# A change to a kernel

A Trainium2 kernel in raw Bass. Each change is traced through the code before it is run; then its result is given, and at the end why.

## The inputs

From the reference program:

~~~python
kernel_name = 'mk_early_fusion_d1_tok_img512_r4_6033d2'
~~~

The reference program's inputs, by name, type and shape:

~~~text
x: float32 [64, 3, 224, 224]
txt: float32 [64, 128, 128]
L0_tok_W: float32 [128, 2352]
L0_tok_b: float32 [128]
L0_tok_class_token: float32 [1, 128]
L0_tok_pos_embed: float32 [65, 128]
L0_attn_W_qkv: float32 [128, 256]
L0_attn_gn_qkv_scale: float32 [256]
L0_attn_gn_qkv_bias: float32 [256]
L0_attn_rel_emb: float32 [32, 511]
L0_attn_gn_out_scale: float32 [128]
L0_attn_gn_out_bias: float32 [128]
L0_ffn_Wg: float32 [128, 8]
L0_ffn_W1: float32 [8, 128, 512]
L0_ffn_b1: float32 [8, 512]
L0_ffn_W2: float32 [8, 512, 128]
L0_ffn_b2: float32 [8, 128]
~~~

## The kernel

This version passes the check below. Parts that the changes do not touch are left out, as marked.

~~~python
from contextlib import ExitStack
import concourse.bass as bass
from concourse import mybir
F32 = mybir.dt.float32
F32R = mybir.dt.float32r
BF16 = mybir.dt.bfloat16
ACT = mybir.ActivationFunctionType
ALU = mybir.AluOpType
AX = mybir.AxisListType.X
P = 128
B, C_IN, IMG = 64, 3, 224
NP_, PATCH = 8, 28
NPATCH = NP_ * NP_
ROWS = C_IN * PATCH
TXT = 128
L = 1 + NPATCH + TXT
PAIRS = B // 2
T2 = 2 * L
H, HD, DK = 8, 16, 8
BH = 2 * H
OCT = 25
LP = 8 * OCT
RW = 2 * L - 1
GRP = 4
NG = (OCT + GRP - 1) // GRP
JC = [(0, 128), (128, L - 128)]
E, FF = 8, 512
NF = E * FF // P
RING = 8
LAG = 4
SUM_LAG = 2
GT = [(0, 97), (97, 97), (194, 96), (290, 96)]
GW = 97
GO = [0, GW, 2 * GW, 3 * GW]
LN_EPS, GN_EPS = 1e-5, 1e-4
NB0 = 2
XT = 4
NT0 = B // NB0
QS0 = PATCH // 4
NTOK = NB0 * NPATCH
X_ALL = 16 * C_IN * NB0
EMBED_FIRST = 9
TOK0 = 6
CO = {}
_at = 0
for _n, _w in (("ident", P), ("ones", P), ("cen", P), ("g8", P), ("g4", P), ("head", 2 * P), ("mask_h", H), ("mask_r", 8), ("mask_q", 8), ("place", HD + HD + HD)):
    CO[_n] = (_at, _w)
    _at += _w
NCONST = _at
EARLY = "st1 txt nb1 xt1 proj gmean gvar gaff nqk swap nv".split()
FIRST = ["cls", "clsv"] + EARLY
OUTPUT = "w2t ot otr ocopy".split()
SCHEDULE = (
    "qs0 ~grow ~w2t vt ~w2t am0 log0 am1 ~w2t qs1 log1 ~w2t qs2 am2 log2 qs3 log3 ~ot am3 log4 log5 ~hres ~bcast log6 log7 qs4 ~xin hkeep log8 log9 log10 ~otr log11 log12 txt tr0 ~a st1 tr1 ~a rel0 ~a tr2 rel1 nb1 tr3 inv rel2 tr4 rel3 tr5 rel4 ~ocopy tr6 xt1 rel5 ~a c rel6 proj pv0 rec0 gmean c pv1 rec1 gvar place0 place1 C gaff c omean c c C C nqk ovar C c C C oaff onorm C oh2 c swap mean2 C var2 nv top C c gate C C c c c c c c c gate2 c c"
).split()
STEPS = [s for s in SCHEDULE if s in ("~a", "~A")] + [s for s in SCHEDULE if s in ("c", "C")]
AHEAD = sum(s in ("~a", "~A") for s in STEPS)
BY_DVE = [f for f, s in enumerate(STEPS) if s in ("~A", "C")]
BY_POOL = [f for f, s in enumerate(STEPS) if s in ("~a", "c")]
assert len(STEPS) == NF and SCHEDULE.count("~w2t") == LAG and AHEAD <= LAG
assert all(f < NF - SUM_LAG for f in BY_DVE)
FILLS = (OCT + 1) // 2
QS = (0, 5, 10, 15, 20, OCT)
AM = (0, 7, 13, 19, OCT)
LOGS = 4
def piece_of(cuts, i):
    o = min(2 * i + 1, OCT - 1)
    return sum(o >= c for c in cuts[1:])
def is_first(t):
    return isinstance(t, int) and t == 0
def resident(nc, ctx):
    sb = lambda n, s: ctx.enter_context(nc.sbuf_tensor(n, s, F32))
    return dict(
        con=sb("con", [P, NCONST]),
        wq_z=sb("wq_z", [P, H * DK]),
        wk_z=sb("wk_z", [P, H * DK]),
        wv_s=sb("wv_s", [P, P]),
        vec=sb("vec", [P, 16]),
        pos_t=sb("pos_t", [P, P]),
        b_bc=sb("b_bc", [P, P]),
        wg_s=sb("wg_s", [P, E]),
        b1_s=sb("b1_s", [P, NF]),
        b2_s=sb("b2_s", [P, E]),
        rv=sb("rv", [P, (LP + P) * HD]),
        w2_s=sb("w2_s", [P, NF, P]),
        rw=sb("rw", [P, RW]),
        rv_in=ctx.enter_context(nc.semaphore("rv_in")),
        w2_in=ctx.enter_context(nc.semaphore("w2_in")),
        const_in=ctx.enter_context(nc.semaphore("const_in")))
N_CONST = 16 * (15 + 8)
def fused_block(nc, arr, tok_scratch, u_scratch, g_scratch, out, R):
    with ExitStack() as ctx:
        sb = lambda n, s, d=F32: ctx.enter_context(nc.sbuf_tensor(n, s, d))
        sem = lambda n: ctx.enter_context(nc.semaphore(n))
        txt, w1 = arr["txt"], arr["w1"]
        con, wq_z, wk_z, wv_s, vec, pos_t, b_bc, wg_s, b1_s, b2_s, rv, w2_s, rw = (
            R[n] for n in "con wq_z wk_z wv_s vec pos_t b_bc wg_s b1_s b2_s rv w2_s rw".split())
        K = {n: con[:, a:a + w] for n, (a, w) in CO.items()}
        ident, ones, g8, g4 = K["ident"], K["ones"], K["g8"], K["g4"]
        b2x2 = sb("b2x2", [P, 1])
        half = sb("half", [P, 4])
# ... lines 102 to 110 left out
        t2 = sb("t2", [P, 2 * LP])
        e2 = sb("e2", [P, 2 * LP])
        q_f, q_mix = (sb(n, [P, 7 * 32]) for n in ("q_f", "q_mix"))
        k_f, k_sw = (sb(n, [P, LP]) for n in ("k_f", "k_sw"))
        st, st_o = sb("st", [P, 4, 6]), sb("st_o", [P, 2, 6])
        mv, mv_o = sb("mv", [P, 4, 2]), sb("mv_o", [P, 2, 2])
        gst, gst_o = (sb(n, [P, 7, 4]) for n in ("gst", "gst_o"))
        a_rep = sb("a_rep", [P, BH, LP])
        mx = sb("mx", [P, 32])
        sm = sb("sm", [P, 2, 32])
        inv = sb("inv", [P, OCT, 8])
# ... lines 122 to 132 left out
        ratio = sb("ratio", [P, T2])
        hres = sb("hres", [P, T2])
        o_s = sb("o_s", [P, 4, P])
        arena = sb("arena", [P, 2 * RING * T2 + 3 * OCT * P + OCT * P // 2 + OCT * L])
        used = 0
        def part(n):
            nonlocal used
            used += n
            return arena[:, used - n:used]
        ring = part(2 * RING * T2)
        gelu1, gelu2 = (ring[:, i * RING * T2:(i + 1) * RING * T2].rearrange("p (f l) -> p f l", l=T2) for i in range(2))
        w1_st = [ring[:, i * 4 * FF:(i + 1) * 4 * FF] for i in range(2)]
        q_bd = part(OCT * P // 2).rearrange("p (o b r) -> p o b r", b=H, r=8)
        a_bd, *pr = (part(OCT * P).rearrange("p (o b r) -> p o b r", b=BH, r=8) for _ in range(3))
        lp = part(OCT * L).rearrange("p (o l) -> p o l", l=L)
        wm = lp[:, :, 0:P].rearrange("p o (b r) -> p o b r", r=8)
        wt = arena[:, 0:PATCH * P].rearrange("p (s c) -> p s c", c=P)
# ... lines 150 to 152 left out
        bank = [ctx.enter_context(nc.psum_tensor(f"bank{i}", [P, 512], F32)) for i in range(8)]
        zb, yb, lg, pv, misc = bank[0:2], bank[2], bank[3:5], bank[5:7], bank[7]
        lt = bank[3:7]
        LN = {"2": (pv[0], t1, t2, rs2)}
        names = """w1_in w1_hi_ready w1_split setup_dve setup_pool setup_act tok_in txt_t h_ready kbn kmv_done kve krstd knb xk_ready xk_t x1 cls_c cls_cc cls_sq cls_v cls_ve cls_rstd qk_ready v_ready
            bn mv_ready gmean gspread gvar gve grstd affine_part affine norm exchanged q_spread a_spread a_masked u_out log_ready max_done log_done
            vt v_copied tr_ready tr0_copied tr1_copied wm_done pv_done pv_ready inv_part inv_ready rec_done o_part obn omv omean ospread ovar ove orstd oaff_part oaffine
            onorm h2_ready logits top_done dl_ready e_ready e1_ready gap_ready p1_part p1_ready gates_t gate_rows g_out p1_bc e_bc rstd_t rstd_rows r_out
            xp_done ffn_in xh_done gtmp otmp rel_ready z_ready z2_done g_done hres_done h_kept pool_sum dve_sum w2_done ot_ready o_t os_ready out_done""".split()
        S = {n: sem(n) for n in names}
# ... lines 163 to 171 left out
        GS, GB, OS, OB, CL = vec[:, 0:4], vec[:, 4:8], vec[:, 8:9], vec[:, 9:10], vec[:, 11:12]
        V2 = lambda t: t[:, 0:T2]
        block = ctx.enter_context(nc.Block())
        def steps(slot, s0, s1):
            return xt[slot].rearrange("p (n s) -> p s n", s=PATCH)[:, s0:s1, :]
        def first_pair(i, attend):
            if EMBED_FIRST <= i < EMBED_FIRST + len(FIRST):
                attend(FIRST[i - EMBED_FIRST], 0)
        def embed_done(eng):
            eng.wait_ge(S["x_used"], 4 * NT0)
# ... lines 182 to 206 left out
        def turns(eng, attend, mlp, end, setup=lambda: None):
            embed_done(eng)
            turn(attend, mlp, end, None, None, 0, 1, setup)
            turn(attend, mlp, end, None, 0, 1, 2)
            with eng.Fori(0, PAIRS - 3) as k:
                turn(attend, mlp, end, k, k + 1, k + 2, k + 3)
            turn(attend, mlp, end, PAIRS - 3, PAIRS - 2, PAIRS - 1, None)
            turn(attend, mlp, end, PAIRS - 2, PAIRS - 1, None, None)
            turn(attend, mlp, end, PAIRS - 1, None, None, None)
        def sum_wait(eng, f, n):
            if f < 0 and is_first(n):
                return
            who, name = (BY_DVE, "dve_sum") if f % NF in BY_DVE else (BY_POOL, "pool_sum")
            eng.wait_ge(S[name], n * len(who) + who.index(f % NF) + 1 - (len(who) if f < 0 else 0))
        def ring_wait(eng, sem_, f, n):
            eng.wait_ge(sem_, n * NF + f + 1)
        @block.sync
        def _(sp):
            def tokens(t, spread_free=lambda: None):
                sp.dma_start(hk[:, 0, :], tok_scratch[bass.ds(t * P, P), :]).then_inc(S["tok_in"], 16)
                spread_free()
                sp.dma_start(hk[:, 1:3, :], txt[bass.ds(t * 2, 2), :, :].rearrange("b t c -> t b c")).then_inc(S["tok_in"], 16)
            def repeat(dst, row, done):
                sp.dma_start(dst, row[0:T2].unsqueeze(0).broadcast_to([P, T2])).then_inc(done, 16)
            def repeat_gates(t):
                sp.wait_ge(S["gate_rows"], t + 1)
                sp.dma_start(g_scratch[0:2, :].rearrange("g (k p) -> (g k) p", k=4), gate_row[:, :]).then_inc(S["g_out"], 16)
                if not is_first(t):
                    sp.wait_ge(S["ffn_in"], t * 2)
                sp.wait_ge(S["g_out"], t * 16 + 16)
                repeat(g_bc[:, 1, :], g_scratch[1, :], S["p1_bc"])
                repeat(g_bc[:, 0, :], g_scratch[0, :], S["e_bc"])
            def spread(t):
                sp.wait_ge(S["norm"], t * 4 + 2)
                for src, x in enumerate((k_f, q_f)):
                    sp.dma_start(u_scratch[src, :, :, :].rearrange("d b i -> b d i"), x[:, 0:LP]).then_inc(S["u_out"], 16)
                sp.wait_ge(S["u_out"], t * 32 + 32)
                sp.dma_start(a_rep[:, :, :], u_scratch[:, :, :, :].rearrange("s d b i -> (s d) (b i)").unsqueeze(1)
                             .broadcast_to([2 * DK, 8, BH * LP])).then_inc(S["a_spread"], 16)
            def store(n):
                sp.wait_ge(S["os_ready"], n * 2 + 4)
                for k, (a, w) in enumerate(GT):
                    sp.dma_start(out[bass.ds(n * T2 + a, w), :], o_s[0:w, k, :]).then_inc(S["out_done"], 16)
            def load(i):
                for b in range(NB0):
                    for c in range(C_IN):
                        src = arr["x"][i * NB0 + b, c, :, :].rearrange("(y r) w -> r y w", r=PATCH)
                        dst = xt[i % XT][c * PATCH:(c + 1) * PATCH, b * NP_ * IMG:(b + 1) * NP_ * IMG]
                        sp.dma_start(dst.rearrange("r (y w) -> r y w", w=IMG), src).then_inc(x_in[i % XT], 16)
# ... lines 256 to 302 left out
        def _(pe):
            mm = nc.tensor.matmul
            def w2_step(f, n):
                if f == 0:
                    pe.wait_ge(S["os_ready"], n * 2 + 2)
                    pe.wait_ge(S["w2_in"], 16)
                sum_wait(pe, f, n)
                mm(yb[:, 0:T2], w2_s[:, f, :], gelu1[:, f % RING, :], start=(f == 0), stop=(f == NF - 1)).then_inc(S["w2_done"], 1)
# ... lines 311 to 324 left out
            def end(s, n, f):
                if s == "w2t":
                    w2_step(f, n)
                elif s == "otr":
                    pe.wait_ge(S["ot_ready"], n + 1)
                    for k, (a, w) in enumerate(GT):
                        i = nc.tensor.transpose(yb[0:w, k * P:(k + 1) * P], osum[:, a:a + w], ident)
                    i.then_inc(S["o_t"], 1)
            def mean_of(t):
                pe.wait_ge(S["h2_ready"], t * 2 + 2)
                mm(LN["2"][0][:, 0:T2], K["cen"], h2[:, :], start=True, stop=True).then_inc(S["mean2"], 1)
            def var_of(t):
                ps, _, sq, _ = LN["2"]
                pe.wait_ge(S["square2"], t + 1)
                for i, a in enumerate(GO):
                    m = mm(ps[0:GW, i:i + 1], sq[:, a:a + GW], ones[:, 0:1], start=True, stop=True)
                m.then_inc(S["var2"], 1)
                for i, a in enumerate(GO):
                    m = mm(pv[1][0:GW, 8 * i:8 * i + 8], t1[:, a:a + GW], wg_s[:, :], start=True, stop=True)
                m.then_inc(S["logits"], 1)
            def turn_rows(x, done):
                for k in range(3):
                    i = nc.tensor.transpose(misc[:, k * P:(k + 1) * P], x[:, k, :], ident)
                i.then_inc(done, 1)
            def transpose_v(t):
                pe.wait_ge(S["norm"], t * 4 + 4)
                for b in range(2):
                    for c, (j0, jn) in enumerate(JC):
                        i = nc.tensor.transpose(misc[0:jn, (2 * b + c) * P:(2 * b + c + 1) * P],
                                                e2[:, b * L + j0:b * L + j0 + jn], ident)
                i.then_inc(S["vt"], 1)
            def attend(s, t):
# ... lines 357 to 390 left out
                elif s[:3] == "log":
                    n = int(s[3:])
                    both = range(n, min(n + 2, FILLS)) if n % 2 == 0 else ()
                    for i in both:
                        if i == 0 or piece_of(QS, i) > piece_of(QS, i - 1):
                            pe.wait_ge(S["q_spread"], t * (len(QS) - 1) + piece_of(QS, i) + 1)
                        if i == 0 or piece_of(AM, i) > piece_of(AM, i - 1):
                            pe.wait_ge(S["a_masked"], t * (len(AM) - 1) + piece_of(AM, i) + 1)
                        if i >= LOGS:
                            pe.wait_ge(S["log_done"], t * FILLS + i - LOGS + 1)
                        for k in range(2 if 2 * i + 1 < OCT else 1):
                            o = 2 * i + k
                            mm(lt[(i + 2) % LOGS][:, k * 256:k * 256 + L], a_bd[:, o, :, :], rw[:, 192 - 8 * o:192 - 8 * o + L], start=(k == 0), stop=False, skip_group_check=True)
                    for k in range(2):
                        for i in both:
                            for half in range(2):
                                rows = slice(64 * half, 64 * half + 64)
                                to = 64 * (half ^ (i % 2))
                                if 2 * i + k < OCT:
                                    m = mm(lt[(i + 2) % LOGS][to:to + 64, k * 256:k * 256 + L], q_bd[rows, 2 * i + k, :, :], (k_sw if i % 2 else k_f)[rows, 0:L],
                                           start=False, stop=True, skip_group_check=True, tile_position=(64 * half, to))
                                    if half == 1 and (k == 1 or 2 * i + 1 == OCT):
                                        m.then_inc(S["log_ready"], 1)
                elif s[:2] == "tr":
                    g = int(s[2])
                    octs = range(g * GRP, min(OCT, (g + 1) * GRP))
                    for c, (j0, jn) in enumerate(JC):
                        if g == 0:
                            pe.wait_ge(S["log_done"], t * FILLS + FILLS - 2 + c)
                        else:
                            pe.wait_ge(S[f"tr{c}_copied"], t * NG + g)
# ... lines 422 to 425 left out
                elif s in ("pv0", "pv1"):
# ... lines 427 to 432 left out
                    for e in range(2):
                        for c, (j0, jn) in enumerate(JC):
                            for j in range(H // 2):
                                hh = 2 * j + e
                                m = mm(pv[b][32 * j:32 * j + 32, 0:LP], v_pad[b][0:jn, c, hh, :],
                                       pr[c][0:jn, :, H * b + hh, :], start=False,
                                       stop=False, skip_group_check=True, tile_position=(0, 32 * j))
                    m.then_inc(S["pv_done"], 1)
                elif s[:3] == "rel":
# ... lines 442 to 451 left out
                    for o in octs:
                        for c, (j0, jn) in enumerate(JC):
                            w = (8 * o + (0 if c else P)) * HD
                            for half in range(2):
                                m = mm(pv[g % 2][64 * half:64 * half + 64, (o - octs[0]) * 64:(o - octs[0]) * 64 + 64],
                                       rv[0:jn, w + 64 * half:w + 64 * half + 64], pr[c][0:jn, o, :, 4 * half:4 * half + 4],
                                       start=(c == 0), stop=(c == 1), skip_group_check=True, tile_position=(0, 64 * half))
                    m.then_inc(S["rel_ready"], 1)
                elif s in ("place0", "place1"):
# ... lines 461 to 480 left out
            def embed(i):
                if i >= 2:
                    pe.wait_ge(S["tok_copied"], i - 1)
                for s in range(PATCH):
                    if s % QS0 == 0:
                        who, piece = divmod(s // QS0, 2)
                        pe.wait_ge(S[("act_packed", "dve_packed")[who]], 2 * i + piece + 1)
                    m = mm(zb[i % 2][:, 0:P], xs[:, s, :], wt[:, s, :], start=(s == 0), stop=(s == PATCH - 1))
                    if s % QS0 == QS0 - 1:
                        m.then_inc(S["x_used"], 1)
            def ready():
                pe.wait_ge(S["w1_split"], 2)
                pe.wait_ge(S["tok_copied"], NT0)
# ... lines 494 to 502 left out
        def _(dve):
            v = nc.vector
            def carry_wait(k):
                v.memset(wait_slot[:, k:k + 1], 0.0)
            def mlp(f, n):
                dve.wait_ge(S["z_ready"], n * NF + f + 1)
                sum_wait(dve, f - RING, n)
                v.tensor_tensor(gelu2[:, f % RING, :], zb[f % 2][:, 0:T2], ratio[:, :], ALU.mult).then_inc(S["z2_done"], 1)
                if f - SUM_LAG in BY_DVE:
                    k = (f - SUM_LAG) % RING
                    dve.wait_ge(S["g_done"], n * (2 * NF) + 2 * (f - SUM_LAG) + 2)
                    v.tensor_tensor(gelu1[:, k, :], gelu1[:, k, :], gelu2[:, k, :], ALU.add).then_inc(S["dve_sum"], 1)
            def end(s, n, _f):
                if s == "ot":
                    dve.wait_ge(S["w2_done"], n * NF + NF + RING)
                    dve.wait_ge(S["hres_done"], n + 1)
                    v.tensor_tensor(osum[:, :], yb[:, 0:T2], hres[:, :], ALU.add).then_inc(S["ot_ready"], 1)
                elif s == "ocopy":
                    dve.wait_ge(S["o_t"], n + 1)
                    dve.wait_ge(S["out_done"], n * 64 + 64)
                    v.tensor_copy(o_s[0:GW, 0:2, :], yb[0:GW, 0:2 * P].rearrange("p (k c) -> p k c", k=2)).then_inc(S["os_ready"], 1)
                    v.tensor_copy(o_s[0:96, 2:4, :], yb[0:96, 2 * P:4 * P].rearrange("p (k c) -> p k c", k=2)).then_inc(S["os_ready"], 1)
            def center(t):
                ps, delta, sq, rs = LN["2"]
                dve.wait_ge(S["mean2"], t + 1)
                v.tensor_copy(V2(delta), ps[:, 0:T2]).then_inc(S["delta2"], 1)
                dve.wait_ge(S["delta2"], t + 1)
                v.tensor_tensor(sq[:, 0:4 * GW], delta[:, 0:4 * GW], delta[:, 0:4 * GW], ALU.mult).then_inc(S["square2"], 1)
            def from_rows(dst, done):
                v.tensor_copy(dst[:, :, 1:1 + NPATCH], misc[:, 0:P].rearrange("p (b l) -> p b l", b=2)).then_inc(done, 1)
                v.tensor_copy(dst[:, :, 1 + NPATCH:], misc[:, P:3 * P].rearrange("p (b l) -> p b l", b=2)).then_inc(done, 1)
            def group_spread(m, stats, gs, psum, ready, tmp, done, t):
                gm, dm, d2, spread = (gs[:, i, 0:m] for i in range(4))
                dve.wait_ge(ready, t + 1)
                v.tensor_copy(gm, psum)
                v.tensor_tensor(dm, stats[:, 0:m, 0], psum, ALU.subtract).then_inc(tmp, 1)
                dve.wait_ge(tmp, t * 2 + 1)
                v.tensor_tensor(d2, dm, dm, ALU.mult).then_inc(tmp, 1)
                dve.wait_ge(tmp, t * 2 + 2)
                v.tensor_tensor(spread, d2, stats[:, 0:m, 1], ALU.add).then_inc(done, 1)
            def group_affine(m, gs, rstd, part, done, scale, bias, t):
                gm, _, d2, _, rs, sc, bi = (gs[:, i, 0:m] for i in range(7))
                dve.wait_ge(rstd, t + 1)
                v.tensor_tensor(sc, scale, rs, ALU.mult).then_inc(part, 1)
                dve.wait_ge(part, t * 2 + 1)
                v.tensor_tensor(d2, gm, sc, ALU.mult).then_inc(part, 1)
                dve.wait_ge(part, t * 2 + 2)
                v.tensor_tensor(bi, bias, d2, ALU.subtract).then_inc(done, 1)
            def inverse_out(b, t):
                dve.wait_ge(S["pv_done"], t * 2 + b + 1)
                v.tensor_copy(t2[:, b * LP:b * LP + L], pv[b][:, 256:256 + L]).then_inc(S["rec_done"], 1)
            def attend(s, t):
# ... lines 555 to 609 left out
                elif s == "gvar":
                    dve.wait_ge(S["gvar"], t + 1)
                    v.tensor_scalar(gst[:, 4, :], lg[1][:, 0:4], GN_EPS, None, ALU.add).then_inc(S["gve"], 1)
                elif s == "gaff":
                    group_affine(4, gst, S["grstd"], S["affine_part"], S["affine"], GS, GB, t)
                elif s[:2] == "am":
                    o0, o1 = AM[int(s[2]):int(s[2]) + 2]
                    if s == "am0":
                        dve.wait_ge(S["a_spread"], t * 16 + 16)
                    v.tensor_tensor(a_bd[:, o0:o1, :, :],
                                    a_rep[:, :, 8 * o0:8 * o1].rearrange("p b (o r) -> p o b r", r=8),
                                    K["mask_q"].unsqueeze(1).unsqueeze(1).broadcast_to([P, o1 - o0, BH, 8]),
                                    ALU.mult).then_inc(S["a_masked"], 1)
                elif s[:3] == "log":
                    i = int(s[3:])
                    w = 2 if 2 * i + 1 < OCT else 1
                    src = lt[(i + 2) % LOGS][:, :].rearrange("p (k x) -> p k x", k=2)[:, 0:w, 0:L]
                    dve.wait_ge(S["log_ready"], t * FILLS + i + 1)
                    v.tensor_reduce(mx[:, 2 * i:2 * i + w], src, AX, ALU.max, negate=True).then_inc(S["max_done"], 1)
                elif s[:2] == "tr":
                    g = int(s[2])
                    w = min(OCT, (g + 1) * GRP) - g * GRP
                    dve.wait_ge(S["tr_ready"], t * 2 * NG + 2 * g + 1)
                    v.tensor_copy(pr[0][:, g * GRP:g * GRP + w, :, :].rearrange("p o b r -> p (o b r)"),
                                  lg[0][:, 0:w * P]).then_inc(S["tr0_copied"], 1)
                elif s == "inv":
                    dve.wait_ge(S["log_done"], t * FILLS + FILLS)
                    v.reciprocal(sm[:, 1, 0:OCT], sm[:, 0, 0:OCT]).then_inc(S["inv_part"], 1)
                    dve.wait_ge(S["inv_part"], t + 1)
                    v.tensor_tensor(inv[:, :, :], sm[:, 1, 0:OCT].unsqueeze(2).broadcast_to([P, OCT, 8]),
# ... lines 640 to 709 left out
            def pack(i):
                for piece in range(2):
                    if i:
                        dve.wait_ge(S["x_used"], 4 * (i - 1) + piece + 3)
                    dve.wait_ge(x_in[i % XT], (i // XT + 1) * X_ALL)
                    s = (2 + piece) * QS0
                    v.tensor_copy(xs[0:ROWS, s:s + QS0, :], steps(i % XT, s, s + QS0)).then_inc(S["dve_packed"], 1)
            def finish_tokens(i):
                o = tok_s[:, i % 2, :]
                dve.wait_ge(S["x_used"], 4 * i + 4)
                if i >= 2:
                    dve.wait_ge(tok_out[i % 2], 16 * (i // 2))
                v.tensor_tensor(o, zb[i % 2][:, 0:P], b_bc[:, :], ALU.add).then_inc(S["tok_added"], 1)
                dve.wait_ge(S["tok_added"], i + 1)
                v.tensor_tensor(o, o, pos_t[:, :], ALU.mult).then_inc(S["tok_copied"], 1)
# ... lines 725 to 743 left out
            def split_w1():
                for piece in range(2):
                    dve.wait_ge(S["w1_hi_ready"], piece + 1)
                    a = slice(2048 * piece, 2048 * piece + 2048)
                    v.tensor_tensor(w1_lo[:, a], w1_st[piece], w1_hi[:, a].bitcast(F32), ALU.subtract).then_inc(S["w1_split"], 1)
# ... lines 749 to 759 left out
        def _(act):
            a = nc.scalar.activation
            def mlp(f, n):
                act.wait_ge(S["z2_done"], n * NF + f + 1)
                ring_wait(act, S["w2_done"], f, n)
                a(gelu1[:, f % RING, :], zb[f % 2][:, 0:T2], ACT.Gelu, bias=b1_s[:, f:f + 1]).then_inc(S["g_done"], 1)
                a(gelu2[:, f % RING, :], gelu2[:, f % RING, :], ACT.Gelu, bias=b1_s[:, f:f + 1]).then_inc(S["g_done"], 1)
            def copy_v(t):
                act.wait_ge(S["vt"], t + 1)
                if not is_first(t):
                    act.wait_ge(S["pv_done"], t * 2)
                for b in range(2):
                    for c, (j0, jn) in enumerate(JC):
                        blk = v_pad[b][0:jn, c, :, :].rearrange("p h n -> p (h n)")
                        dst = bass.AP(tensor=blk.tensor, offset=blk.offset, ap=[list(blk.ap[0]), [64, H // 2], [32 + HD, 2], [1, HD]])
                        a(dst, misc[0:jn, (2 * b + c) * P:(2 * b + c + 1) * P].rearrange("p (j e d) -> p j e d", j=H // 2, e=2),
                          ACT.Copy).then_inc(S["v_copied"], 1)
            def attend(s, t):
# ... lines 778 to 783 left out
                elif s == "nqk":
                    act.wait_ge(S["affine"], t + 1)
                    for k, dst in enumerate((q_f, k_f)):
                        a(dst[:, 0:L], misc[:, 256 * k:256 * k + L], ACT.Identity,
                          bias=bi[:, k:k + 1], scale=sc[:, k:k + 1]).then_inc(S["norm"], 1)
                elif s == "swap":
                    act.wait_ge(S["norm"], t * 4 + 2)
                    if not is_first(t):
                        act.wait_ge(S["log_ready"], t * FILLS)
                    a4 = lambda x: x.rearrange("p (m e x) -> p m e x", e=2, x=16)
                    a(a4(q_mix[:, :])[:, :, 0, :], a4(q_f[:, :])[:, :, 0, :], ACT.Copy).then_inc(S["exchanged"], 1)
                    for b in range(2):
                        here, there = slice(64 * b, 64 * b + 64), slice(64 - 64 * b, 128 - 64 * b)
                        a(a4(q_mix[there, :])[:, 0:6, 1, :], a4(q_f[here, :])[:, 0:6, 1, :], ACT.Copy).then_inc(S["exchanged"], 1)
                        a(k_sw[there, 0:L], k_f[here, 0:L], ACT.Copy).then_inc(S["exchanged"], 1)
                elif s == "nv":
                    for b in range(2):
                        a(e2[:, b * L:(b + 1) * L], lg[0][:, b * L:(b + 1) * L], ACT.Identity,
                          bias=bi[:, 2 + b:3 + b], scale=sc[:, 2 + b:3 + b]).then_inc(S["norm"], 1)
                elif s == "vt":
                    copy_v(t)
                elif s == "hkeep":
                    if not is_first(t):
                        act.wait_ge(S["hres_done"], t)
                    a(h2[:, :], h[:, :, :].rearrange("p b l -> p (b l)"), ACT.Copy).then_inc(S["h_kept"], 1)
                elif s[:3] == "log":
                    i = int(s[3:])
                    w = 2 if 2 * i + 1 < OCT else 1
                    if i == 0 and not is_first(t):
                        act.wait_ge(S["pv_ready"], t * 2)
                    act.wait_ge(S["max_done"], t * FILLS + i + 1)
                    for k in range(w):
                        o = 2 * i + k
                        m = a(lp[:, o, 0:L], lt[(i + 2) % LOGS][:, k * 256:k * 256 + L], ACT.Exp, bias=mx[:, o:o + 1],
                              accum_out=sm[:, 0, o:o + 1])
                    m.then_inc(S["log_done"], 1)
                elif s[:2] == "tr":
                    g, jn = int(s[2]), JC[1][1]
                    w = min(OCT, (g + 1) * GRP) - g * GRP
                    act.wait_ge(S["tr_ready"], t * 2 * NG + 2 * g + 2)
                    a(pr[1][0:jn, g * GRP:g * GRP + w, :, :].rearrange("p o b r -> p (o b r)"),
                      lg[1][0:jn, 0:w * P], ACT.Copy).then_inc(S["tr1_copied"], 1)
                elif s == "onorm":
                    act.wait_ge(S["oaffine"], t + 1)
                    for b in range(2):
                        bs = slice(b * LP, b * LP + L)
                        a(t2[:, bs], t1[:, bs], ACT.Identity, bias=gst_o[:, 6, b:b + 1], scale=gst_o[:, 5, b:b + 1]).then_inc(S["onorm"], 1)
                elif s == "xin":
                    act.wait_ge(S["xp_done"], t + 1)
                    a(x_hi[:, :], V2(t2), ACT.Copy).then_inc(S["xh_done"], 1)
            for dst, src in [(R["con"][:, :], arr["consts"]), (R["wq_z"][:, :], arr["wq"]), (R["wk_z"][:, :], arr["wk"]),
# ... lines 835 to 837 left out
                             (R["b2_s"][:, :], arr["b2"])]:
                act.dma_start(dst, src).then_inc(R["const_in"], 16)
            for r in range(8):
                c0 = 126 - r
                act.dma_start(R["rw"][r:P - 7 + r:8, :], arr["rel_rev"][:, c0:c0 + RW]).then_inc(R["const_in"], 16)
            def pack(i):
                for piece in range(2):
                    if i:
                        act.wait_ge(S["x_used"], 4 * (i - 1) + piece + 1)
                    act.wait_ge(x_in[i % XT], (i // XT + 1) * X_ALL)
                    s = piece * QS0
                    a(xs[0:ROWS, s:s + QS0, :], steps(i % XT, s, s + QS0), ACT.Copy).then_inc(S["act_packed"], 1)
            def store_tokens(i):
                act.wait_ge(S["tok_copied"], i + 1)
                act.dma_start(tok_scratch[i * P:(i + 1) * P, :], tok_s[:, i % 2, :]).then_inc(tok_out[i % 2], 16)
            def round_w1():
                act.wait_ge(S["w1_in"], 32)
                for piece in range(2):
                    a(w1_hi[:, 2048 * piece:2048 * piece + 2048], w1_st[piece], ACT.Copy).then_inc(S["w1_hi_ready"], 1)
# ... lines 857 to 868 left out
        def _(pool):
            g = nc.gpsimd
            def gelu_sum(f, n):
                pool.wait_ge(S["g_done"], n * (2 * NF) + 2 * f + 2)
                g.tensor_tensor(gelu1[:, f % RING, :], gelu1[:, f % RING, :], gelu2[:, f % RING, :], ALU.add).then_inc(S["pool_sum"], 1)
            def mlp(f, n):
                if f - SUM_LAG in BY_POOL:
                    gelu_sum(f - SUM_LAG, n)
            def end(s, n, f):
                if s == "w2t" and f >= NF - SUM_LAG:
                    gelu_sum(f, n)
            def rsqrt(x, ready, done, t):
                pool.wait_ge(ready, t + 1)
                g.tensor_tensor(x, x, half[0:x.shape[0], 0:1].broadcast_to(list(x.shape)), ALU.pow).then_inc(done, 1)
            def attend(s, t):
# ... lines 884 to 890 left out
                    rsqrt(gst[:, 4, :], S["gve"], S["grstd"], t)
                elif s == "ovar":
                    rsqrt(gst_o[:, 4, 0:2], S["ove"], S["orstd"], t)
                elif s[:2] == "qs":
                    o0, o1 = QS[int(s[2]):int(s[2]) + 2]
                    if s == "qs0":
                        pool.wait_ge(S["exchanged"], t * 5 + 5)
                        if not is_first(t):
                            pool.wait_ge(S["log_ready"], t * FILLS)
                    g.tensor_tensor(q_bd[:, o0:o1, :, :],
                                    q_mix[:, 8 * o0:8 * o1].rearrange("p (o r) -> p o r", r=8).unsqueeze(2).broadcast_to([P, o1 - o0, H, 8]),
                                    K["mask_h"].unsqueeze(1).unsqueeze(3).broadcast_to([P, o1 - o0, H, 8]), ALU.mult).then_inc(S["q_spread"], 1)
                elif s == "gate":
                    pool.wait_ge(S["dl_ready"], t + 1)
                    g.tensor_tensor(ep[0:GW, 0:4], half[0:GW, 1:2].broadcast_to([GW, 4]), dl[0:GW, 0:4], ALU.pow).then_inc(S["e_ready"], 1)
            g.memset(wt[64:P, :, :], 0.0).then_inc(S["wt_zeroed"], 1)
            g.memset(xs[64:P, 0:PATCH // 2, :], 0.0).then_inc(S["zeroed"], 1)
            pool.wait_ge(S["setup_dve"], 5)
            pool.wait_ge(S["const_in"], N_CONST)
            for i in range(NT0):
                first_pair(i, attend)
            turns(pool, attend, mlp, end)
def build(nc, a, out):
    tok_scratch = nc.dram_tensor("tok_scratch", (B * NPATCH, P), F32, kind="Internal").ap()
    u_scratch = nc.dram_tensor("u_scratch", (2, DK, BH, LP), F32, kind="Internal").ap()
    g_scratch = nc.dram_tensor("g_scratch", (3, 4 * GW), F32, kind="Internal").ap()
    with ExitStack() as ctx:
        R = resident(nc, ctx)
        fused_block(nc, a, tok_scratch, u_scratch, g_scratch, out.rearrange("b l c -> (b l) c"), R)
def shape_constants(np):
    c = np.zeros((P, NCONST), np.float32)
    p = np.arange(P)
    def put(name, value):
        a, w = CO[name]
        c[:, a:a + w] = value
    put("ident", np.eye(P))
    put("ones", 1.0 / P)
    put("head", (p[:, None, None] // 8 == 8 * np.arange(2)[None, :, None] + p[None, None] // HD).reshape(P, -1))
    put("cen", np.eye(P) - 1.0 / P)
    put("g8", (p[:, None] // 8 == p[None] // 8) / 8.0)
    put("g4", (p[:, None] // 4 == p[None] // 4) / 4.0)
    put("mask_h", p[:, None] % 64 // DK == np.arange(H)[None])
    put("mask_r", p[:, None] // HD == np.arange(8)[None])
    put("mask_q", p[:, None] % 8 == np.arange(8)[None])
    w = np.zeros((P, 3 * HD))
    w[:, HD:2 * HD] = p[:, None] % HD == np.arange(HD)[None]
    put("place", w)
    return c
def kernel(**inputs):
# ... lines 940 to 945 left out
    def gn_columns(v):
        q, k, val = (v.reshape(H, 2 * HD)[:, s].reshape(-1) for s in parts)
        return [np.concatenate([q, q]), np.concatenate([k, k]), val, val]
# ... lines 949 to 964 left out
    aps = {k[3:]: nc.dram_tensor(k, v.shape, mybir.dt.from_np(v.dtype), kind="ExternalInput").ap() for k, v in arrays.items()}
    out = nc.dram_tensor("out", (B, L, P), F32, kind="ExternalOutput").ap()
# ... lines 967 to 969 left out
~~~

## The check

Each version is built for the chip and then run in the instruction-level simulator with its race detector on. The run must end, and the outputs must be finite and agree with the reference within bounds. A version can fail by a data race, a semaphore race, a deadlock, NaN or inf, wrong values, a read of memory that it has not written, or a refusal by the build. The simulator fills memory that was never written with NaN and refuses most reads of bytes that still belong to an earlier tile. The race detector takes semaphore waits and drains, with what follows from them, as order. Queue order serves between TensorE's matmuls and transposes, except in the row-tile case below; on another engine it does not order a compute instruction's write after an earlier compute instruction's read, whatever the distance. It also counts as data races, when nothing orders them, two engines on one PSUM bank and 32-partition quadrant, reads included; two matmuls from different row tiles of one tiling mode into one bank and quadrant; and two Pool instructions in which different Q7 cores both read or both write the same 16 partitions, the cores being counted from each operand's start partition. A wait on an engine's compute instruction covers its earlier compute instructions. Most reads of SBUF or PSUM bytes last written under another tensor's name are refused, padding included.

## Change 1, to the kernel above

~~~diff
--- before.py
+++ after.py
@@ -20,7 +20,8 @@
 BH = 2 * H
 OCT = 25
 LP = 8 * OCT
-RW = 2 * L - 1
+RW = 2 * L + 3
+LH = 4 * (OCT + 1)
 GRP = 4
 NG = (OCT + GRP - 1) // GRP
 JC = [(0, 128), (128, L - 128)]
@@ -43,15 +44,15 @@
 TOK0 = 6
 CO = {}
 _at = 0
-for _n, _w in (("ident", P), ("ones", P), ("cen", P), ("g8", P), ("g4", P), ("head", 2 * P), ("mask_h", H), ("mask_r", 8), ("mask_q", 8), ("place", HD + HD + HD)):
+for _n, _w in (("ident", P), ("ones", P), ("cen", P), ("g8", P), ("g4", P), ("head", 2 * P), ("mask_h", H), ("mask_r", 8), ("mask_q", 8), ("mask_i", 4), ("place", HD + HD + HD)):
     CO[_n] = (_at, _w)
     _at += _w
 NCONST = _at
-EARLY = "st1 txt nb1 xt1 proj gmean gvar gaff nqk swap nv".split()
+EARLY = "st1 txt nb1 xt1 proj gmean gvar gaff nqk halve swap nv".split()
 FIRST = ["cls", "clsv"] + EARLY
 OUTPUT = "w2t ot otr ocopy".split()
 SCHEDULE = (
-    "qs0 ~grow ~w2t vt ~w2t am0 log0 am1 ~w2t qs1 log1 ~w2t qs2 am2 log2 qs3 log3 ~ot am3 log4 log5 ~hres ~bcast log6 log7 qs4 ~xin hkeep log8 log9 log10 ~otr log11 log12 txt tr0 ~a st1 tr1 ~a rel0 ~a tr2 rel1 nb1 tr3 inv rel2 tr4 rel3 tr5 rel4 ~ocopy tr6 xt1 rel5 ~a c rel6 proj pv0 rec0 gmean c pv1 rec1 gvar place0 place1 C gaff c omean c c C C nqk ovar C c C C oaff onorm C oh2 c swap mean2 C var2 nv top C c gate C C c c c c c c c gate2 c c"
+    "qs0 ~grow ~w2t vt ~w2t am0 log0 am1 ~w2t qs1 log1 ~w2t qs2 am2 log2 qs3 log3 ~ot am3 log4 log5 ~hres ~bcast log6 log7 qs4 ~xin hkeep log8 log9 log10 ~otr log11 log12 txt tr0 ~a st1 tr1 ~a rel0 ~a tr2 rel1 nb1 tr3 inv rel2 tr4 rel3 tr5 rel4 ~ocopy tr6 xt1 rel5 ~a c rel6 proj pv0 rec0 gmean c pv1 rec1 gvar place0 place1 C gaff c omean c c C C nqk halve ovar C c C C oaff onorm C oh2 c swap mean2 C var2 nv top C c gate C C c c c c c c c gate2 c c"
 ).split()
 STEPS = [s for s in SCHEDULE if s in ("~a", "~A")] + [s for s in SCHEDULE if s in ("c", "C")]
 AHEAD = sum(s in ("~a", "~A") for s in STEPS)
@@ -63,9 +64,10 @@
 QS = (0, 5, 10, 15, 20, OCT)
 AM = (0, 7, 13, 19, OCT)
 LOGS = 4
+def octets(i):
+    return [o for o in (4 * (i // 2) + i % 2, 4 * (i // 2) + i % 2 + 2) if o < OCT]
 def piece_of(cuts, i):
-    o = min(2 * i + 1, OCT - 1)
-    return sum(o >= c for c in cuts[1:])
+    return sum(octets(i)[-1] >= c for c in cuts[1:])
 def is_first(t):
     return isinstance(t, int) and t == 0
 def resident(nc, ctx):
@@ -111,11 +113,13 @@
         t2 = sb("t2", [P, 2 * LP])
         e2 = sb("e2", [P, 2 * LP])
         q_f, q_mix = (sb(n, [P, 7 * 32]) for n in ("q_f", "q_mix"))
-        k_f, k_sw = (sb(n, [P, LP]) for n in ("k_f", "k_sw"))
+        k_f = sb("k_f", [P, 7 * 32])
+        k_sw = sb("k_sw", [P, LP])
+        u_f = sb("u_f", [P, 2, 2, LH])
         st, st_o = sb("st", [P, 4, 6]), sb("st_o", [P, 2, 6])
         mv, mv_o = sb("mv", [P, 4, 2]), sb("mv_o", [P, 2, 2])
         gst, gst_o = (sb(n, [P, 7, 4]) for n in ("gst", "gst_o"))
-        a_rep = sb("a_rep", [P, BH, LP])
+        a_rep = sb("a_rep", [P, BH, LH])
         mx = sb("mx", [P, 32])
         sm = sb("sm", [P, 2, 32])
         inv = sb("inv", [P, OCT, 8])
@@ -133,7 +137,7 @@
         ratio = sb("ratio", [P, T2])
         hres = sb("hres", [P, T2])
         o_s = sb("o_s", [P, 4, P])
-        arena = sb("arena", [P, 2 * RING * T2 + 3 * OCT * P + OCT * P // 2 + OCT * L])
+        arena = sb("arena", [P, max(2 * RING * T2 + 3 * OCT * P + OCT * L, PATCH * (P + NTOK * (1 + XT)))])
         used = 0
         def part(n):
             nonlocal used
@@ -142,8 +146,9 @@
         ring = part(2 * RING * T2)
         gelu1, gelu2 = (ring[:, i * RING * T2:(i + 1) * RING * T2].rearrange("p (f l) -> p f l", l=T2) for i in range(2))
         w1_st = [ring[:, i * 4 * FF:(i + 1) * 4 * FF] for i in range(2)]
-        q_bd = part(OCT * P // 2).rearrange("p (o b r) -> p o b r", b=H, r=8)
-        a_bd, *pr = (part(OCT * P).rearrange("p (o b r) -> p o b r", b=BH, r=8) for _ in range(3))
+        q_bd = part(OCT * P // 2).rearrange("p (m h r) -> p m h r", h=H, r=4)
+        a_bd = part(OCT * P // 2).rearrange("p (o b r) -> p o b r", b=BH, r=4)
+        pr = [part(OCT * P).rearrange("p (o i e h r) -> p o i e h r", i=2, e=2, h=H, r=4) for _ in range(2)]
         lp = part(OCT * L).rearrange("p (o l) -> p o l", l=L)
         wm = lp[:, :, 0:P].rearrange("p o (b r) -> p o b r", r=8)
         wt = arena[:, 0:PATCH * P].rearrange("p (s c) -> p s c", c=P)
@@ -155,7 +160,7 @@
         lt = bank[3:7]
         LN = {"2": (pv[0], t1, t2, rs2)}
         names = """w1_in w1_hi_ready w1_split setup_dve setup_pool setup_act tok_in txt_t h_ready kbn kmv_done kve krstd knb xk_ready xk_t x1 cls_c cls_cc cls_sq cls_v cls_ve cls_rstd qk_ready v_ready
-            bn mv_ready gmean gspread gvar gve grstd affine_part affine norm exchanged q_spread a_spread a_masked u_out log_ready max_done log_done
+            bn mv_ready gmean gspread gvar gve grstd affine_part affine norm exchanged halved q_spread a_spread a_masked u_out log_ready max_done log_done
             vt v_copied tr_ready tr0_copied tr1_copied wm_done pv_done pv_ready inv_part inv_ready rec_done o_part obn omv omean ospread ovar ove orstd oaff_part oaffine
             onorm h2_ready logits top_done dl_ready e_ready e1_ready gap_ready p1_part p1_ready gates_t gate_rows g_out p1_bc e_bc rstd_t rstd_rows r_out
             xp_done ffn_in xh_done gtmp otmp rel_ready z_ready z2_done g_done hres_done h_kept pool_sum dve_sum w2_done ot_ready o_t os_ready out_done""".split()
@@ -237,12 +242,14 @@
                 repeat(g_bc[:, 1, :], g_scratch[1, :], S["p1_bc"])
                 repeat(g_bc[:, 0, :], g_scratch[0, :], S["e_bc"])
             def spread(t):
-                sp.wait_ge(S["norm"], t * 4 + 2)
-                for src, x in enumerate((k_f, q_f)):
-                    sp.dma_start(u_scratch[src, :, :, :].rearrange("d b i -> b d i"), x[:, 0:LP]).then_inc(S["u_out"], 16)
-                sp.wait_ge(S["u_out"], t * 32 + 32)
-                sp.dma_start(a_rep[:, :, :], u_scratch[:, :, :, :].rearrange("s d b i -> (s d) (b i)").unsqueeze(1)
-                             .broadcast_to([2 * DK, 8, BH * LP])).then_inc(S["a_spread"], 16)
+                for half in range(2):
+                    sp.wait_ge(S["halved"], t * 4 + 2 * half + 2)
+                    for src in range(2):
+                        sp.dma_start(u_scratch[half, src, :, :, :].rearrange("d b i -> b d i"), u_f[:, half, src, :]).then_inc(S["u_out"], 16)
+                sp.wait_ge(S["u_out"], t * 64 + 64)
+                for half in range(2):
+                    sp.dma_start(a_rep[64 * half:64 * half + 64, :, :], u_scratch[half, :, :, :, :].rearrange("s d b i -> (s d) (b i)").unsqueeze(0)
+                                 .broadcast_to([4, 2 * DK, BH * LH])).then_inc(S["a_spread"], 16)
             def store(n):
                 sp.wait_ge(S["os_ready"], n * 2 + 4)
                 for k, (a, w) in enumerate(GT):
@@ -398,18 +405,27 @@
                             pe.wait_ge(S["a_masked"], t * (len(AM) - 1) + piece_of(AM, i) + 1)
                         if i >= LOGS:
                             pe.wait_ge(S["log_done"], t * FILLS + i - LOGS + 1)
-                        for k in range(2 if 2 * i + 1 < OCT else 1):
-                            o = 2 * i + k
-                            mm(lt[(i + 2) % LOGS][:, k * 256:k * 256 + L], a_bd[:, o, :, :], rw[:, 192 - 8 * o:192 - 8 * o + L], start=(k == 0), stop=False, skip_group_check=True)
+                        mm(lt[(i + 2) % LOGS][:, 0:1], ident, K["place"][:, 0:1], start=True, stop=False, skip_group_check=True)
+                    for k in range(2):
+                        for half in range(2):
+                            for img in range(2):
+                                for i in both:
+                                    rows = slice(64 * half, 64 * half + 64)
+                                    rh = half ^ (i % 2)
+                                    to = 64 * img + 32 * rh
+                                    for o in octets(i)[k:k + 1]:
+                                        x0 = 196 - 8 * o - 4 * rh
+                                        mm(lt[(i + 2) % LOGS][to:to + 32, 256 * k:256 * k + L], a_bd[rows, o, 8 * img:8 * img + 8, :], rw[rows, x0:x0 + L],
+                                           start=False, stop=False, skip_group_check=True, tile_position=(64 * half, to))
                     for k in range(2):
                         for i in both:
                             for half in range(2):
                                 rows = slice(64 * half, 64 * half + 64)
                                 to = 64 * (half ^ (i % 2))
-                                if 2 * i + k < OCT:
-                                    m = mm(lt[(i + 2) % LOGS][to:to + 64, k * 256:k * 256 + L], q_bd[rows, 2 * i + k, :, :], (k_sw if i % 2 else k_f)[rows, 0:L],
+                                for o in octets(i)[k:k + 1]:
+                                    m = mm(lt[(i + 2) % LOGS][to:to + 64, k * 256:k * 256 + L], q_bd[rows, 2 * o:2 * o + 2, :, :], (k_sw if i % 2 else k_f)[rows, 0:L],
                                            start=False, stop=True, skip_group_check=True, tile_position=(64 * half, to))
-                                    if half == 1 and (k == 1 or 2 * i + 1 == OCT):
+                                    if half == 1 and o == octets(i)[-1]:
                                         m.then_inc(S["log_ready"], 1)
                 elif s[:2] == "tr":
                     g = int(s[2])
@@ -435,7 +451,7 @@
                             for j in range(H // 2):
                                 hh = 2 * j + e
                                 m = mm(pv[b][32 * j:32 * j + 32, 0:LP], v_pad[b][0:jn, c, hh, :],
-                                       pr[c][0:jn, :, H * b + hh, :], start=False,
+                                       pr[c][0:jn, :, b, :, hh, :], start=False,
                                        stop=False, skip_group_check=True, tile_position=(0, 32 * j))
                     m.then_inc(S["pv_done"], 1)
                 elif s[:3] == "rel":
@@ -454,7 +470,7 @@
                             w = (8 * o + (0 if c else P)) * HD
                             for half in range(2):
                                 m = mm(pv[g % 2][64 * half:64 * half + 64, (o - octs[0]) * 64:(o - octs[0]) * 64 + 64],
-                                       rv[0:jn, w + 64 * half:w + 64 * half + 64], pr[c][0:jn, o, :, 4 * half:4 * half + 4],
+                                       rv[0:jn, w + 64 * half:w + 64 * half + 64], pr[c][0:jn, o, :, half, :, :],
                                        start=(c == 0), stop=(c == 1), skip_group_check=True, tile_position=(0, 64 * half))
                     m.then_inc(S["rel_ready"], 1)
                 elif s in ("place0", "place1"):
@@ -612,13 +628,22 @@
                     v.tensor_scalar(gst[:, 4, :], lg[1][:, 0:4], GN_EPS, None, ALU.add).then_inc(S["gve"], 1)
                 elif s == "gaff":
                     group_affine(4, gst, S["grstd"], S["affine_part"], S["affine"], GS, GB, t)
+                elif s == "halve":
+                    dve.wait_ge(S["norm"], t * 4 + 2)
+                    if not is_first(t):
+                        dve.wait_ge(S["u_out"], t * 64)
+                    quads = lambda x: x[:, :].rearrange("p (m e r) -> p m e r", e=4, r=4)[:, 0:13, :, :]
+                    to = lambda part, src: u_f[:, part, src, :].rearrange("p (m e r) -> p m e r", e=2, r=4)
+                    for part, cut in ((0, slice(0, 4, 3)), (1, slice(1, 3))):
+                        for src, x in enumerate((k_f, q_f)):
+                            v.tensor_copy(to(part, src), quads(x)[:, :, cut, :]).then_inc(S["halved"], 1)
                 elif s[:2] == "am":
                     o0, o1 = AM[int(s[2]):int(s[2]) + 2]
                     if s == "am0":
-                        dve.wait_ge(S["a_spread"], t * 16 + 16)
+                        dve.wait_ge(S["a_spread"], t * 32 + 32)
                     v.tensor_tensor(a_bd[:, o0:o1, :, :],
-                                    a_rep[:, :, 8 * o0:8 * o1].rearrange("p b (o r) -> p o b r", r=8),
-                                    K["mask_q"].unsqueeze(1).unsqueeze(1).broadcast_to([P, o1 - o0, BH, 8]),
+                                    a_rep[:, :, 4 * o0:4 * o1].rearrange("p b (o r) -> p o b r", r=4),
+                                    K["mask_i"].unsqueeze(1).unsqueeze(1).broadcast_to([P, o1 - o0, BH, 4]),
                                     ALU.mult).then_inc(S["a_masked"], 1)
                 elif s[:3] == "log":
                     i = int(s[3:])
@@ -630,7 +655,7 @@
                     g = int(s[2])
                     w = min(OCT, (g + 1) * GRP) - g * GRP
                     dve.wait_ge(S["tr_ready"], t * 2 * NG + 2 * g + 1)
-                    v.tensor_copy(pr[0][:, g * GRP:g * GRP + w, :, :].rearrange("p o b r -> p (o b r)"),
+                    v.tensor_copy(pr[0][:, g * GRP:g * GRP + w, :, :, :, :].rearrange("p o i e h r -> p (o i e h r)"),
                                   lg[0][:, 0:w * P]).then_inc(S["tr0_copied"], 1)
                 elif s == "inv":
                     dve.wait_ge(S["log_done"], t * FILLS + FILLS)
@@ -790,11 +815,11 @@
                     act.wait_ge(S["norm"], t * 4 + 2)
                     if not is_first(t):
                         act.wait_ge(S["log_ready"], t * FILLS)
-                    a4 = lambda x: x.rearrange("p (m e x) -> p m e x", e=2, x=16)
+                    a4 = lambda x: x.rearrange("p (m e x) -> p m e x", e=2, x=8)
                     a(a4(q_mix[:, :])[:, :, 0, :], a4(q_f[:, :])[:, :, 0, :], ACT.Copy).then_inc(S["exchanged"], 1)
                     for b in range(2):
                         here, there = slice(64 * b, 64 * b + 64), slice(64 - 64 * b, 128 - 64 * b)
-                        a(a4(q_mix[there, :])[:, 0:6, 1, :], a4(q_f[here, :])[:, 0:6, 1, :], ACT.Copy).then_inc(S["exchanged"], 1)
+                        a(a4(q_mix[there, :])[:, 0:12, 1, :], a4(q_f[here, :])[:, 0:12, 1, :], ACT.Copy).then_inc(S["exchanged"], 1)
                         a(k_sw[there, 0:L], k_f[here, 0:L], ACT.Copy).then_inc(S["exchanged"], 1)
                 elif s == "nv":
                     for b in range(2):
@@ -808,20 +833,18 @@
                     a(h2[:, :], h[:, :, :].rearrange("p b l -> p (b l)"), ACT.Copy).then_inc(S["h_kept"], 1)
                 elif s[:3] == "log":
                     i = int(s[3:])
-                    w = 2 if 2 * i + 1 < OCT else 1
                     if i == 0 and not is_first(t):
                         act.wait_ge(S["pv_ready"], t * 2)
                     act.wait_ge(S["max_done"], t * FILLS + i + 1)
-                    for k in range(w):
-                        o = 2 * i + k
-                        m = a(lp[:, o, 0:L], lt[(i + 2) % LOGS][:, k * 256:k * 256 + L], ACT.Exp, bias=mx[:, o:o + 1],
+                    for k, o in enumerate(octets(i)):
+                        m = a(lp[:, o, 0:L], lt[(i + 2) % LOGS][:, k * 256:k * 256 + L], ACT.Exp, bias=mx[:, 2 * i + k:2 * i + k + 1],
                               accum_out=sm[:, 0, o:o + 1])
                     m.then_inc(S["log_done"], 1)
                 elif s[:2] == "tr":
                     g, jn = int(s[2]), JC[1][1]
                     w = min(OCT, (g + 1) * GRP) - g * GRP
                     act.wait_ge(S["tr_ready"], t * 2 * NG + 2 * g + 2)
-                    a(pr[1][0:jn, g * GRP:g * GRP + w, :, :].rearrange("p o b r -> p (o b r)"),
+                    a(pr[1][0:jn, g * GRP:g * GRP + w, :, :, :, :].rearrange("p o i e h r -> p (o i e h r)"),
                       lg[1][0:jn, 0:w * P], ACT.Copy).then_inc(S["tr1_copied"], 1)
                 elif s == "onorm":
                     act.wait_ge(S["oaffine"], t + 1)
@@ -838,8 +861,8 @@
                              (R["b2_s"][:, :], arr["b2"])]:
                 act.dma_start(dst, src).then_inc(R["const_in"], 16)
             for r in range(8):
-                c0 = 126 - r
-                act.dma_start(R["rw"][r:P - 7 + r:8, :], arr["rel_rev"][:, c0:c0 + RW]).then_inc(R["const_in"], 16)
+                c0 = 122 - r % 4
+                act.dma_start(R["rw"][16 * r:16 * r + 16, :], arr["rel_rev"][:, c0:c0 + RW]).then_inc(R["const_in"], 16)
             def pack(i):
                 for piece in range(2):
                     if i:
@@ -897,9 +920,9 @@
                         pool.wait_ge(S["exchanged"], t * 5 + 5)
                         if not is_first(t):
                             pool.wait_ge(S["log_ready"], t * FILLS)
-                    g.tensor_tensor(q_bd[:, o0:o1, :, :],
-                                    q_mix[:, 8 * o0:8 * o1].rearrange("p (o r) -> p o r", r=8).unsqueeze(2).broadcast_to([P, o1 - o0, H, 8]),
-                                    K["mask_h"].unsqueeze(1).unsqueeze(3).broadcast_to([P, o1 - o0, H, 8]), ALU.mult).then_inc(S["q_spread"], 1)
+                    g.tensor_tensor(q_bd[:, 2 * o0:2 * o1, :, :],
+                                    q_mix[:, 8 * o0:8 * o1].rearrange("p (m r) -> p m r", r=4).unsqueeze(2).broadcast_to([P, 2 * (o1 - o0), H, 4]),
+                                    K["mask_h"].unsqueeze(1).unsqueeze(3).broadcast_to([P, 2 * (o1 - o0), H, 4]), ALU.mult).then_inc(S["q_spread"], 1)
                 elif s == "gate":
                     pool.wait_ge(S["dl_ready"], t + 1)
                     g.tensor_tensor(ep[0:GW, 0:4], half[0:GW, 1:2].broadcast_to([GW, 4]), dl[0:GW, 0:4], ALU.pow).then_inc(S["e_ready"], 1)
@@ -912,7 +935,7 @@
             turns(pool, attend, mlp, end)
 def build(nc, a, out):
     tok_scratch = nc.dram_tensor("tok_scratch", (B * NPATCH, P), F32, kind="Internal").ap()
-    u_scratch = nc.dram_tensor("u_scratch", (2, DK, BH, LP), F32, kind="Internal").ap()
+    u_scratch = nc.dram_tensor("u_scratch", (2, 2, DK, BH, LH), F32, kind="Internal").ap()
     g_scratch = nc.dram_tensor("g_scratch", (3, 4 * GW), F32, kind="Internal").ap()
     with ExitStack() as ctx:
         R = resident(nc, ctx)
@@ -925,13 +948,14 @@
         c[:, a:a + w] = value
     put("ident", np.eye(P))
     put("ones", 1.0 / P)
-    put("head", (p[:, None, None] // 8 == 8 * np.arange(2)[None, :, None] + p[None, None] // HD).reshape(P, -1))
+    put("head", (p[:, None, None] // 64 * 8 + p[:, None, None] % 32 // 4 == 8 * np.arange(2)[None, :, None] + p[None, None] // HD).reshape(P, -1))
     put("cen", np.eye(P) - 1.0 / P)
     put("g8", (p[:, None] // 8 == p[None] // 8) / 8.0)
     put("g4", (p[:, None] // 4 == p[None] // 4) / 4.0)
     put("mask_h", p[:, None] % 64 // DK == np.arange(H)[None])
     put("mask_r", p[:, None] // HD == np.arange(8)[None])
-    put("mask_q", p[:, None] % 8 == np.arange(8)[None])
+    put("mask_q", p[:, None] // 32 % 2 * 4 + p[:, None] % 4 == np.arange(8)[None])
+    put("mask_i", p[:, None] // 16 % 4 == np.arange(4)[None])
     w = np.zeros((P, 3 * HD))
     w[:, HD:2 * HD] = p[:, None] % HD == np.arange(HD)[None]
     put("place", w)
~~~

### Trace

1. The hunks, in order.
 - `RW` becomes 389 and `LH` is 104.
 - A `mask_i` constant and a `halve` step (in `EARLY` and the schedule) are added.
 - `octets`/`piece_of` pair octets of one parity per PSUM fill.
 - `k_f` becomes 224 wide, `u_f` is new, `a_rep` shrinks.
 - The arena is resized. `q_bd` is viewed as (m h r) with r=4, `a_bd` is halved, `pr` is (o i e h r).
 - Semaphore `halved` is added.
 - `spread` sends four DMAs out and two in.
 - PE `log` gets a clearing matmul, 64x32 tiles for `a_bd`, and new `q_bd` indices. `pv` and `rel` reindex `pr`.
 - DVE gets `halve`, `am` with `mask_i`, and a new copy view. ACT `swap`, `log`, `tr` and the `rw` DMAs change.
 - Pool `qs`, `u_scratch`, `head`, `mask_q` and `mask_i` change.

2. Space. Arena parts: 6176 + 1600 + 1600 + 6400 + 4825 = 20601. The other arm of the max is 28*768 = 21504, which is taken; the old size was 22201. `a_rep` falls from 3200 to 1664 words, while `u_f` adds 416 and `k_f` 24. The total shrinks.

3. Do the fills still cover every octet, and is each wait sufficient? `octets(0)`=[0,2], `octets(1)`=[1,3], `octets(6)`=[12,14], `octets(11)`=[21,23], `octets(12)`=[24]. All 25 appear once. `AM` pieces for i=3, 6 and 9 are 1, 2 and 3; `QS` pieces for i=2, 4, 7 and 10 are 1, 2, 3 and 4. Both are nondecreasing and use the larger octet, so the waits cover both operands. PE `log8` needs am3, which DVE issues before its `log4`; `log10` needs qs4, which Pool issues before its step `log8`. No cycle shows. The maxima sit at `mx[:, 2i+k]` on both sides, and `sm` is indexed by octet.

4. Clearing: `mm(lt[...][:, 0:1], ident, K["place"][:, 0:1], start=True`. The first 16 `place` columns are zero. The Trainium skill's PSUM page says such a matmul clears the bits of the whole bank in the quadrants written, here all four. Column 0 then holds 0 with its bit set; elsewhere the first `a_bd` matmul overwrites, and `q_bd` adds.

5. Can two row tiles meet in one bank and quadrant? For `a_bd`, i even: half 0 gives `to` 0 and 64, half 1 gives 32 and 96. For i odd the two are exchanged. `lt[(i+2)%4]` keeps parity per bank, so one row tile owns each quadrant. The following `q_bd` matmuls are 64x64, a different tiling mode from 64x32, so the check's rule for one mode is not met. Their half 0 covers quadrants 0 and 1 for even i, half 1 covers 2 and 3, disjoint as well.

6. Is the relative term on logits right? `halve` part 0 takes quads 0,3,4,7,..., part 1 takes 1,2,5,6,.... For octet 1, half 0: index 1 is quad 3 = 2*1+1, and `rh = 0^1 = 1`. For octet 2, half 0: quad 4, `rh` 0. These match. The `rw` column: 196-8o-4rh + 122-r = 318-8o-(4rh+r), equal to the old 192-8o+126-r for query r. The extremes are x0 = 196 (196+193 = 389 = `RW`) and x0 = 0 at o=24, rh=1. Rel rows end at 122+389 = 511 as before. Partition 16*r+(s d) agrees among `rw`, `a_rep` and `mask_i`.

7. Is `halved`/`u_out` ordered? Each turn adds 4 to `halved`, matched by t*4+2 and t*4+4, and 64 to `u_out`. `halve` waits `t * 64` before overwriting `u_f`, so the earlier reads are done. `a_spread` gets 32 and `am0` waits t*32+32.

8. Padding. `halve` reads columns 0..207 of `q_f` and `k_f`; `swap` now reads `q_f` 208..215. `nqk` writes only 0..192. Whether setup zeroes the rest lies in left-out lines; the old `swap` already read `q_f` up to 207, but `k_f` 200..207 are new bytes. This stays undecided and carries no verdict.

9. `swap` with x=8: odd octets 1..23 are exchanged (0:12), even ones copied, octet 24 included. The `q_bd` columns (2, 8, 4) go to `64*(half^(i%2))`, the image's block. So the partition of a logit row is 64*image + 32*e + 4*h + r with query 8o+4e+r. `head` (p//64*8 + p%32//4) and `mask_q` (p//32%2*4 + p%4) agree.

10. `pr` has that row order along its free axis, so `i` is image and `e` the quad. In pv, `pr[c][0:jn, :, b, :, hh, :]` picks image b and gives (o, e, r), 200 columns in query order. This is correct.

11. In rel, the old moving operand was `pr[c][0:jn, o, :, 4 * half:4 * half + 4]`: all 16 image-heads, with query offsets 4*half..4*half+3. The stationary `rv[0:jn, w + 64 * half:w + 64 * half + 64]` is untouched and holds those same four offsets (16 columns each). What does the new `pr[c][0:jn, o, half, :, :, :]` select? The first index after `o` is `i`, the image. So half picks one image with both quads (e, h, r), not quad `half` of both images.

12. With numbers, o=0, half=0: the 64 columns were image 0 queries 0..3 then image 1 queries 0..3. They are now image 0 queries 0..3 then image 0 queries 4..7. The second 32 meet the `rv` shifts of queries 0..3 and land in the columns that held image 1's queries 0..3. For half=1: image 1 queries 0..3 land where image 0's queries 4..7 belong. No diff line changes `rv` or what reads the rel output afterwards (left out, unaltered), so the old column meaning (image, head, r) stands. The shapes agree (64 columns), so the build and the race detector have nothing to object to.

13. Size of the error: those columns are unnormalised exponentials of another query or another image, each relative to its own row maximum, while the scaling later is that of the intended row. Half of the relative-value contributions are therefore wrong in scale as well as in weights, ahead of a group normalisation. The values remain finite.

14. Weighing: step 11 is certain on every schedule. The padding of step 8 would fail earlier, as a read of unwritten memory, but only if unseen setup leaves some of those columns unwritten. The orderings in steps 3, 5 and 7 close. The forecast is a run that ends, finite, with the relative-value part of the attention mixing images and quads, so the outputs should miss the reference.

Verdict before the run: it gives wrong values (chance of passing: 6 in 100).

### Result

The version passed the check.

## Why change 1 passed

A near version failed with a data race:

~~~text
PsumBankConflict: PSUM bank conflict (core 0): PE WRITE(bank5) and the earlier PE WRITE(bank5) both use PSUM bank 5, partitions 32-63, and nothing orders them: the earlier instruction is PE instruction #922 and engine PE is only synchronized with PE instructions through #911. PSUM collision: two Tensor Engine matmuls from different row tiles (stationary operands at SBUF partitions 64 and 0, tiling mode 64x32) write the same PSUM bank quadrant (partitions 32-63 and 32-63) without ordering. The PE array runs different row tiles of one tiling mode concurrently; on trn2 this is NRT error 1004 (PSUM_COLLISION) at 4 or more fp32 columns per matmul and silently wrong sums at 1-2 columns.
[cut]
~~~

From that version to this one (the hunks that bear on the fault; 2 others are left out):

~~~diff
--- before.py
+++ after.py
@@ -65,7 +65,8 @@
 AM = (0, 7, 13, 19, OCT)
 LOGS = 4
+def octets(i):
+    return [o for o in (4 * (i // 2) + i % 2, 4 * (i // 2) + i % 2 + 2) if o < OCT]
 def piece_of(cuts, i):
-    o = min(2 * i + 1, OCT - 1)
-    return sum(o >= c for c in cuts[1:])
+    return sum(octets(i)[-1] >= c for c in cuts[1:])
 def is_first(t):
     return isinstance(t, int) and t == 0
@@ -410,12 +411,10 @@
                             for img in range(2):
                                 for i in both:
-                                    o = 2 * i + (k ^ (i % 2))
-                                    rh = half ^ (o % 2)
-                                    if o < OCT:
-                                        rows = slice(64 * half, 64 * half + 64)
-                                        to = 64 * img + 32 * rh
-                                        at = 256 * (o % 2)
+                                    rows = slice(64 * half, 64 * half + 64)
+                                    rh = half ^ (i % 2)
+                                    to = 64 * img + 32 * rh
+                                    for o in octets(i)[k:k + 1]:
                                         x0 = 196 - 8 * o - 4 * rh
-                                        mm(lt[(i + 2) % LOGS][to:to + 32, at:at + L], a_bd[rows, o, 8 * img:8 * img + 8, :], rw[rows, x0:x0 + L],
+                                        mm(lt[(i + 2) % LOGS][to:to + 32, 256 * k:256 * k + L], a_bd[rows, o, 8 * img:8 * img + 8, :], rw[rows, x0:x0 + L],
                                            start=False, stop=False, skip_group_check=True, tile_position=(64 * half, to))
                     for k in range(2):
@@ -424,8 +423,8 @@
                                 rows = slice(64 * half, 64 * half + 64)
                                 to = 64 * (half ^ (i % 2))
-                                if 2 * i + k < OCT:
-                                    m = mm(lt[(i + 2) % LOGS][to:to + 64, k * 256:k * 256 + L], q_bd[rows, 4 * i + 2 * k:4 * i + 2 * k + 2, :, :], (k_sw if i % 2 else k_f)[rows, 0:L],
+                                for o in octets(i)[k:k + 1]:
+                                    m = mm(lt[(i + 2) % LOGS][to:to + 64, k * 256:k * 256 + L], q_bd[rows, 2 * o:2 * o + 2, :, :], (k_sw if i % 2 else k_f)[rows, 0:L],
                                            start=False, stop=True, skip_group_check=True, tile_position=(64 * half, to))
-                                    if half == 1 and (k == 1 or 2 * i + 1 == OCT):
+                                    if half == 1 and o == octets(i)[-1]:
                                         m.then_inc(S["log_ready"], 1)
                 elif s[:2] == "tr":
@@ -808,9 +816,9 @@
                     if not is_first(t):
                         act.wait_ge(S["log_ready"], t * FILLS)
-                    a4 = lambda x: x.rearrange("p (m e x) -> p m e x", e=2, x=16)
+                    a4 = lambda x: x.rearrange("p (m e x) -> p m e x", e=2, x=8)
                     a(a4(q_mix[:, :])[:, :, 0, :], a4(q_f[:, :])[:, :, 0, :], ACT.Copy).then_inc(S["exchanged"], 1)
                     for b in range(2):
                         here, there = slice(64 * b, 64 * b + 64), slice(64 - 64 * b, 128 - 64 * b)
-                        a(a4(q_mix[there, :])[:, 0:6, 1, :], a4(q_f[here, :])[:, 0:6, 1, :], ACT.Copy).then_inc(S["exchanged"], 1)
+                        a(a4(q_mix[there, :])[:, 0:12, 1, :], a4(q_f[here, :])[:, 0:12, 1, :], ACT.Copy).then_inc(S["exchanged"], 1)
                         a(k_sw[there, 0:L], k_f[here, 0:L], ACT.Copy).then_inc(S["exchanged"], 1)
                 elif s == "nv":
@@ -826,11 +834,9 @@
                 elif s[:3] == "log":
                     i = int(s[3:])
-                    w = 2 if 2 * i + 1 < OCT else 1
                     if i == 0 and not is_first(t):
                         act.wait_ge(S["pv_ready"], t * 2)
                     act.wait_ge(S["max_done"], t * FILLS + i + 1)
-                    for k in range(w):
-                        o = 2 * i + k
-                        m = a(lp[:, o, 0:L], lt[(i + 2) % LOGS][:, k * 256:k * 256 + L], ACT.Exp, bias=mx[:, o:o + 1],
+                    for k, o in enumerate(octets(i)):
+                        m = a(lp[:, o, 0:L], lt[(i + 2) % LOGS][:, k * 256:k * 256 + L], ACT.Exp, bias=mx[:, 2 * i + k:2 * i + k + 1],
                               accum_out=sm[:, 0, o:o + 1])
                     m.then_inc(S["log_done"], 1)
~~~

The place most likely to break is one logits bank receiving `a_bd` matmuls from two row tiles. Each is a 64x32 tile at row `64 * half`, written to `to = 64 * img + 32 * rh`.

With `rh = half ^ (i % 2)` and `octets(i)` returning octets of one parity, a fill's `a_bd` matmuls send rows 0 only to quadrants 0 and 2 and rows 64 only to 1 and 3, or the reverse for odd i. So among the `a_bd` matmuls, all of one tiling mode, no quadrant of a bank meets two row tiles within a fill; the 64x64 `q_bd` matmuls that follow are of another mode.

The near version paired `o = 2 * i + (k ^ (i % 2))`, both parities, in one bank with `rh = half ^ (o % 2)`. For i = 0, octet 0 with half 1 and octet 1 with half 0 both write partitions 32-63. The message reports that quadrant of bank 5, with stationary operands at partitions 64 and 0. Bank 5 is `lt[2]`, so the fill is likely 0, 4 or 8. The rule is the message's, and the PSUM page agrees: different row tiles of one tiling mode may not write one bank and quadrant unordered.

Changing the pairing moved the rest with it: `x=8` in `swap`, `2 * o:2 * o + 2` for `q_bd`, and `octets(i)` in the exponentials. `rel` takes `pr[c][0:jn, o, :, half, :, :]`, quad `half` of both images, as before.

On a chip. No chip run of this version is shown, and a pass in the simulator leaves that open.

The trace in hindsight. Steps 11 to 13 went wrong through a misquotation. Step 11 writes `pr[c][0:jn, o, half, :, :, :]`, but the changed line is `pr[c][0:jn, o, :, half, :, :]`. The view is `"p (o i e h r) -> p o i e h r"`, so the free colon is the image and `half` indexes the quad e. The 64 columns are (image, head, r), the order that `pr[c][0:jn, o, :, 4 * half:4 * half + 4]` gave before. Reading the six indices against that view would have shown it before the run.

The mixing of images in step 12, the error size in step 13 and the ranking in step 14 all fall with it; the passing version has no such fault. The padding question of step 8 also did no harm: the run read those columns without a refusal, though the line that writes them is not printed. Step 5 asked the decisive question about row tiles and closed it correctly.

To carry over. When a tensor view gains axes, copy each changed index from the diff and match it position by position to the rearrange string. When matmuls are split into row tiles, list for each bank and tiling mode which row tile writes each quadrant over the whole fill.
